# A change to a kernel

A Trainium2 kernel in raw Bass. Each change is traced through the code before it is run; then its result is given, and at the end why.

## The inputs

From the reference program:

~~~python
kernel_name = 'mk_audio_tower_d1_tok_audfeat1024_r4_a3ce44'
~~~

The reference program's inputs, by name, type and shape:

~~~text
x: float32 [64, 2, 4096]
L0_tok_W_embed: float32 [32, 2, 7]
L0_tok_b_embed: float32 [32]
L0_tok_W_proj: float32 [128, 512, 1]
L0_tok_b_proj: float32 [128]
L0_attn_W_in: float32 [256, 1024]
L0_attn_conv_w: float32 [512, 1, 4]
L0_attn_conv_b: float32 [512]
L0_attn_W_xproj: float32 [512, 33]
L0_attn_w_dt: float32 [512]
L0_attn_b_dt: float32 [512]
L0_attn_A_log: float32 [512, 16]
L0_attn_D_param: float32 [512]
L0_attn_W_out: float32 [512, 256]
L0_ffn_w_gate: float32 [256, 8]
L0_ffn_wi: float32 [8, 256, 512]
L0_ffn_wg: float32 [8, 256, 512]
L0_ffn_wo: float32 [8, 512, 256]
~~~

## The kernel

This version passes the check below. Parts that the changes do not touch are left out, as marked.

~~~python
from contextlib import ExitStack
import concourse.bass as bass
from concourse import mybir
ALU = mybir.AluOpType
ACT = mybir.ActivationFunctionType
AX_X = mybir.AxisListType.X
F32 = mybir.dt.float32
BF16 = mybir.dt.bfloat16
I32 = mybir.dt.int32
U32 = mybir.dt.uint32
P = 128
def audio_tower(nc, x, W_embed, b_embed, W_proj, b_proj, W_in, conv_w, conv_b, W_xproj, w_dt, b_dt, A_log,
                D_param, W_out, w_gate, wi, wg, wo, out):
    B, CI, L = x.shape
# ... lines 15 to 17 left out
    DS = W_proj.shape[1] // CM
    C = L // DS
# ... lines 20 to 22 left out
    NCH = DI // P
    NK = C // P
    S = A_log.shape[1]
    TAPS = conv_w.shape[2]
    R = 2 * S + 1
    E = w_gate.shape[1]
    H = wi.shape[2]
    NH = H // P
    GB = 4
    GT = GB * T
# ... lines 33 to 36 left out
    ROW = C + 2
# ... lines 38 to 40 left out
    MW = 2 * NK * H + NH * C
# ... lines 42 to 46 left out
    assert T == P and GT == 512 and C == 256 and NCH == 4 and G % 2 == 0 and S == 16 and H == 512
    rows_dram = nc.dram_tensor("expert_rows", [E * REG + P, ROW], F32).ap()
    ssm_dram = nc.dram_tensor("ssm_rows", [G, R, GT], F32).ap()
    h_dram = nc.dram_tensor("h_saved_rows", [G, P, GB * C], F32).ap()
    with ExitStack() as ctx:
        def sb(name, shape, dt=F32):
            return ctx.enter_context(nc.sbuf_tensor(name, shape, dt))
        def sem(name):
            return ctx.enter_context(nc.semaphore(name))
# ... lines 56 to 59 left out
        w_out_sb = sb("w_out_sb", [P, NCH, C])
# ... lines 61 to 68 left out
        wdt = sb("wdt", [P, NCH])
        bdt = sb("bdt", [P, NCH])
# ... lines 71 to 73 left out
        key_w = sb("key_w", [P, GB, E])
# ... lines 75 to 85 left out
        assert X_AT + 2 * SCN == E * MW
        w_moe = arena[:, :].rearrange("p (e m) -> p e m", e=E)
        delta = sb("delta", [P, NCH, GT])
        soft = sb("soft", [P, NCH, GT])
# ... lines 90 to 95 left out
        draw = sb("draw", [P, GT])
        ssm_sb = sb("ssm_sb", [R, GT])
        hnew = sb("hnew", [P, GB, C])
        hres = sb("hres", [P, GB, C])
        xw = sb("xw", [P, GB, NK, KX])
        xn = sb("xn", [P, GB, C])
        xnt = sb("xnt", [P, NK, GT])
        h2 = sb("h2", [P, GB, C])
        xt = [hres[0:KX, 2 * m:2 * m + 2, :].rearrange("p b c -> p (b c)") for m in range(2)]
        row = sb("row", [P, GB, ROW])
        xn2t = xn[:, :, :].rearrange("p (k b) c -> p k (b c)", k=NK)
        stat = sb("stat", [P, 2, GB, 6])
        mv = sb("mv", [P, 2, GB, 2])
        veps = sb("veps", [P, 2, GB])
        rstd = sb("rstd", [P, 2, GB])
        negm = sb("negm", [P, 2, GB])
        shift = sb("shift", [P, 2, GB])
        lmax = sb("lmax", [P, GB])
# ... lines 114 to 122 stand in the diff
        e_last = z[0:1, 1, 0:KX]
        bp_row = z[0:1, 2, 0:T]
        wp_sb = z[:, 3, :]
        wpt = u[:, 0, :].rearrange("p (j t) -> p j t", j=NJ)
        ne = sb("ne", [1, E])
        ebase = sb("ebase", [P, E])
        jlim = sb("jlim", [1, TOKENS // P])
        tile_no = sb("tile_no", [1, NT])
        cmp1 = z[0:1, 0, 0:E * (TOKENS // P)].rearrange("p (e j) -> p e j", e=E)
# ... lines 132 to 136 left out
        e_of, t_of, r_of, b_of = (hnew[0:1, i, 0:NT] for i in range(4))
# ... lines 138 to 142 left out
        xgt = [xnt[:, i, 0:C] for i in range(2)]
        sg = [xn2t[:, i, :] for i in range(2)]
        act = [z[:, 2 + i, :] for i in range(2)]
        actt = [z[:, i, :] for i in range(2)]
        yt = [hres[:, i, :] for i in range(2)]
        tok_id = [sb(f"tok_id{i}", [P, 1], U32) for i in range(XB)]
        tok_w = [sb(f"tok_w{i}", [P, 1]) for i in range(XB)]
        psum = ctx.enter_context(nc.psum_tensor("psum", [P, 8, 512], F32))
        dA = [psum[:, 2 * i:2 * i + 2, :] for i in range(2)]
# ... lines 152 to 161 stand in the diff
        px, pt = psum[:, 6, :], psum[:, 7, :]
        s_emb = sem("s_emb")
        s_par = sem("s_par")
        s_wts = sem("s_wts")
        s_win = sem("s_win")
        s_band0 = sem("s_band0")
        s_const = sem("s_const")
        s_ctmp = sem("s_ctmp")
        s_zero = sem("s_zero")
# ... lines 171 to 185 left out
        stat1 = sem("stat1")
        stat2 = sem("stat2")
# ... lines 188 to 207 left out
        abs_ready = sem("abs_ready")
# ... lines 209 to 217 left out
        skip_done = sem("skip_done")
        sum_done = sem("sum_done")
        gate_done = sem("gate_done")
        o_full = sem("o_full")
        h2_ready = sem("h2_ready")
        h2_stored = sem("h2_stored")
        row_ready = sem("row_ready")
        t_full = sem("t_full")
        xn2t_ready = sem("xn2t_ready")
# ... lines 227 to 232 stand in the diff
        scattered = sem("scattered")
        second_set = sem("second_set")
        first_set = sem("first_set")
        tok_step = sem("tok_step")
        dv = sem("dv")
        padded = sem("padded")
        w_loaded = sem("w_loaded")
        tab_ready = sem("tab_ready")
        pad_ready = sem("pad_ready")
# ... lines 242 to 247 left out
        silu_ready = sem("silu_ready")
        act_ready = sem("act_ready")
        at_full = sem("at_full")
        actt_ready = sem("actt_ready")
        y_full = sem("y_full")
        y_ready = sem("y_ready")
        added = sem("added")
        N_EMB = 2 + DS + SPC
        N_PAR = 6
# ... lines 257 to 263 stand in the diff
        passed = {name: sem(f"passed_{name}") for name in ("pe", "dve", "pool", "sp", "act")}
        def apart(eng, name):
            eng.sem_inc(passed[name], 1)
        def steps(eng, step, tail):
            step(0, 0, True, True, True, False)
            step(1, 1, False, True, True, False)
            with eng.Fori(2, G - 3, 2) as g:
                step(g, 0, False, False, True, False)
                step(g + 1, 1, False, False, True, False)
# ... lines 273 to 275 left out
        def load_windows(eng, g, batches):
            for b in batches:
                def win(first_row, rows_, cut, width):
                    at0 = first_row * DS - PAD + cut
                    src = x[bass.ds(g * GB + b, 1), :, at0:at0 + width]
                    return bass.AP(tensor=src.tensor, offset=src.offset,
# ... lines 282 to 291 left out
        def _(sp):
# ... lines 293 to 304 left out
            def load_x(g):
                ahead(sp, tx_full, 2 * g)
                apart(sp, "sp")
                load_windows(sp, g, range(GB))
            def save_h(g):
                sp.wait_ge(emb_free, 2 * (g + 1))
                apart(sp, "sp")
                sp.dma_start(h_dram[bass.ds(g, 1), :, :].rearrange("a p c -> (a p) c"),
                             hnew[:, :, :].rearrange("p b c -> p (b c)")).then_inc(h_saved, 16)
            def load_hres(g, saves):
                sp.wait_ge(emb_full, 2 * saves)
                apart(sp, "sp")
                sp.wait_ge(h_saved, 16 * saves)
                apart(sp, "sp")
                sp.dma_start(hres[:, :, :].rearrange("p b c -> p (b c)"),
                             h_dram[bass.ds(g, 1), :, :].rearrange("a p c -> (a p) c")).then_inc(hres_loaded, 16)
            def store_h2(g):
                sp.wait_ge(h2_ready, 2 * g + 2)
                apart(sp, "sp")
                sp.dma_start(out[bass.ds(g * GB, GB), :, :].rearrange("b o l -> o b l"), h2[:, :, :])\
                    .then_inc(h2_stored, 16)
            def spread(dst, g, first, count):
                src = ssm_dram[bass.ds(g, 1), first:first + count, :]
                return sp.dma_start(dst, bass.AP(tensor=src.tensor, offset=src.offset, ap=[[0, P], [1, count * GT]]))
            def share_ssm(g):
                sp.wait_ge(ssm_done, g + 1)
                apart(sp, "sp")
# ... lines 332 to 334 left out
                apart(sp, "sp")
                ahead(sp, relu_ready, NCH * g)
                apart(sp, "sp")
                spread(draw[:, :], g, 0, 1).then_inc(draw_loaded, 16)
                for q in range(NQ):
                    ahead(sp, dbx_ready, UN * (g - 1) + UN - NQ + q + 1)
                    apart(sp, "sp")
                    spread(flat(b_rep[:, q * QN:(q + 1) * QN, :]), g, 1 + q * QN, QN).then_inc(b_loaded[q], 16)
                    ahead(sp, hc_ready, HU * (g - 1) + HU - HC + 2 * q + 2)
                    apart(sp, "sp")
# ... lines 345 to 354 left out
            def step(g, par, first, second, more, last):
                if not first:
                    load_hres(g - 1, min(g + 2, G) if isinstance(g, int) else g + 2)
                if more:
                    load_x(g + 2)
                if not first:
# ... lines 361 to 363 left out
                if more:
# ... lines 365 to 395 left out
            def load_tile(i, k, first):
                if not first:
# ... lines 398 to 409 left out
        def _(pool):
# ... lines 411 to 418 left out
            for dst, src in ((cb, conv_b), (wdt, w_dt), (bdt, b_dt), (dpar, D_param)):
                pool.dma_start(dst[:, :], src.rearrange("(c p) -> p c", p=P), allow_slow_non_contiguous=True)\
# ... lines 421 to 425 left out
            pool.iota(key_w[:, :, :], pattern=[[0, GB], [-1, E]], base=E, channel_multiplier=0,
# ... lines 427 to 437 left out
            def rsqrt(g, which, ready, done):
                pool.wait_ge(ready, g + 1)
                apart(pool, "pool")
                pool.tensor_scalar(veps[:, which, :], mv[:, which, :, 1], EPS, 1.0, ALU.add, ALU.mult)\
                    .then_inc(pow_step[which], 1)
                pool.tensor_scalar(negm[:, which, :], mv[:, which, :, 0], -1.0, 1.0, ALU.mult, ALU.mult)\
                    .then_inc(pow_step[which], 1)
                pool.wait_ge(pow_step[which], 3 * g + 2)
                apart(pool, "pool")
                pool.tensor_tensor(rstd[:, which, :], veps[:, which, :], half[:, :], ALU.pow)\
                    .then_inc(pow_step[which], 1)
                pool.wait_ge(pow_step[which], 3 * g + 3)
                apart(pool, "pool")
                pool.tensor_tensor(shift[:, which, :], negm[:, which, :], rstd[:, which, :], ALU.mult)\
                    .then_inc(done, 1)
            def add_delta(g, c):
# ... lines 454 to 456 left out
                pool.tensor_tensor(delta[:, c, :], delta[:, c, :], soft[:, c, :], ALU.add).then_inc(delta_ready, 1)
            def make_u(g, par, c):
                pool.wait_ge(delta_ready, NCH * g + c + 1)
                ahead(pool, dbx_ready, UN * (g - 1) + NQ * (c + 1))
                pool.tensor_tensor(u[:, c, :], delta[:, c, :], xc[par][:, c, :], ALU.mult).then_inc(u_ready, 1)
            def make_dbx(g, k):
# ... lines 463 to 465 left out
                if c == 0:
                    pool.wait_ge(b_loaded[q], 16 * (g + 1))
                ahead(pool, scan_done, HU * g + 2 * k - 2)
                rep = u[:, c, :].rearrange("p (a t) -> p a t", a=1).broadcast_to([P, QN, GT])
                pool.tensor_tensor(dBx[k % 2], rep, b_rep[:, q * QN:(q + 1) * QN, :], ALU.mult).then_inc(dbx_ready, 1)
            def first_row(g):
                pool.wait_ge(slot_ready, g + 1)
                apart(pool, "pool")
                pool.wait_ge(row_ready, g + 1)
# ... lines 475 to 481 stand in the diff
                pool.tensor_scalar(tokf[:, :], tokf[:, :], float(GT), 1.0, ALU.add, ALU.mult)
# ... lines 483 to 490 stand in the diff
                    apart(pool, "pool")
                for b in (b0, b0 + 1):
                    pool.indirect_dma_start(
                        out=rows_dram[:, :], out_offset=bass.IndirectOffsetOnAxis(ap=slot[:, k, b:b + 1], axis=0),
                        in_=row[:, b, :], in_offset=None).then_inc(scattered, 16)
            def step(g, par, first, second, more, last):
                add_delta(g, 0)
                make_u(g, par, 0)
                for k in range(UN):
                    make_dbx(g, k)
                    if k in (0, 1, 4):
                        c = {0: 1, 1: 2, 4: 3}[k]
                        add_delta(g, c)
                        make_u(g, par, c)
                    if not second:
                        if k == 0:
                            second_row(g - 2)
                        if k in (1, 2):
                            scatter(g - 2, 1, 2 * (k - 1))
# ... lines 510 to 521 stand in the diff
                scatter(g - 1, 1, 2)
                rsqrt(g, 1, stat2, pow2)
                first_row(g)
                scatter(g, 0, 0)
                scatter(g, 0, 2)
                second_row(g)
                scatter(g, 1, 0)
                scatter(g, 1, 2)
            pool.wait_ge(s_const, 9)
            rsqrt(0, 0, stat1, pow1)
            steps(pool, step, tail)
            pool.wait_ge(h2_stored, 16 * G)
            def add_tile(i, k, first):
                pool.wait_ge(y_ready, i + 1)
                if not first:
                    pool.wait_ge(added, 16 * i)
                apart(pool, "pool")
                pool.indirect_dma_start(
                    out=out.rearrange("b o l -> (b o) l"),
                    out_offset=bass.IndirectOffsetOnAxis(ap=tok_id[k][:, 0:1], axis=0), in_=yt[k % 2],
                    in_offset=None, bounds_check=TOKENS - 1, oob_is_err=False, compute_op=ALU.add).then_inc(added, 16)
# ... lines 543 to 548 left out
        def _(actq):
# ... lines 550 to 554 left out
            actq.activation(w_eff[:, :], bank_b[0:KX, 0:T], ACT.Copy).then_inc(s_weffc, 1)
            def evac_xt(g, m):
                actq.wait_ge(tx_full, 2 * g + m + 1)
                if m == 0:
                    ahead(actq, h2_ready, 2 * (g - 2))
                nc.scalar.activation(xt[m], bank_a[0:KX, :], ACT.Copy).then_inc(tx_free, 1)
            def evac_h(g, m):
                actq.wait_ge(emb_full, 2 * g + m + 1)
                if m == 0:
                    ahead(actq, h_saved, 16 * g)
                dst = hnew[:, 2 * m:2 * m + 2, :].rearrange("p b c -> p (b c)")
                nc.scalar.activation(dst, bank_a, ACT.Copy).then_inc(emb_free, 1)
            def norm1(g):
                actq.wait_ge(pow1, g + 1)
                ahead(actq, xnt_full, NK * g)
                ahead(actq, l_full, g - 2)
                for b in range(GB):
                    last = nc.scalar.activation(xn[:, b, :], hnew[:, b, :], ACT.Identity, scale=rstd[:, 0, b:b + 1],
                                                bias=shift[:, 0, b:b + 1])
# ... lines 574 to 577 left out
            def evac_xi(g, c, bank=bank_a):
                actq.wait_ge(xi_full, NCH * g + c + 1)
                ahead(actq, conv_full, NCH * g + c - 1)
                nc.scalar.activation(xi[c % 2][:, :, TAPS - 1:XI], bank.rearrange("p (b t) -> p b t", b=GB), ACT.Copy)\
                    .then_inc(xi_done, 1)
            def evac_conv(g, par, c, bank=bank_a):
                actq.wait_ge(conv_full, NCH * g + c + 1)
                if c == 0:
                    ahead(actq, skip_done, NCH * (g - 1))
                    ahead(actq, u_ready, NCH * (g - 1))
                nc.scalar.activation(xc[par][:, c, :], bank, ACT.Identity, bias=cb[:, c:c + 1]).then_inc(conv_done, 1)
            def silu_x(g, par):
                actq.wait_ge(conv_done, NCH * (g + 1))
                nc.scalar.activation(xc[par], xc[par], ACT.Silu).then_inc(xc_ready, 1)
            def evac_ssm(g):
# ... lines 593 to 608 stand in the diff
                nc.scalar.activation(soft[:, :, :], soft[:, :, :], ACT.Ln, bias=1.0).then_inc(ln_ready, 1)
            def softplus_relu(g, c):
                ahead(actq, u_ready, NCH * (g - 1) + c + 1)
                ahead(actq, dA_ready, HU * (g - 1) + HC * (c + 1))
                nc.scalar.activation(delta[:, c, :], draw[:, :], ACT.Relu, scale=wdt[:, c:c + 1], bias=bdt[:, c:c + 1])\
                    .then_inc(relu_ready, 1)
            def evac_z(g, c):
                actq.wait_ge(z_full, NCH * g + c + 1)
                ahead(actq, gate_done, NCH * (g - 1) + c + 1)
# ... lines 618 to 621 left out
            def exps(g, k):
# ... lines 623 to 625 left out
                ahead(actq, hc_ready, HU * g + k - 1)
# ... lines 627 to 629 left out
                for i in range(2):
# ... lines 631 to 633 left out
                    last = nc.scalar.activation(o, d, ACT.Exp, scale=a_neg[:, c, n:n + 1])
                last.then_inc(dA_ready, 1)
            def norm2(g, part):
                if part == 0:
                    actq.wait_ge(pow2, g + 1)
                    ahead(actq, scattered, 16 * 2 * GB * g)
                for b in (2 * part, 2 * part + 1):
                    last = nc.scalar.activation(row[:, b, 0:C], h2[:, b, :], ACT.Identity, scale=rstd[:, 1, b:b + 1],
                                                bias=shift[:, 1, b:b + 1])
                if part == 1:
                    last.then_inc(row_ready, 1)
            def evac_xn2t(g, k):
                actq.wait_ge(t_full, NK * g + k + 1)
                nc.scalar.activation(xn2t[:, k, :], bank_b, ACT.Copy).then_inc(xn2t_ready, 1)
# ... lines 648 to 653 stand in the diff
                for m in range(2):
                    evac_h(0, m)
                actq.wait_ge(s_par, 16 * N_PAR)
                actq.activation(a_neg[:, :, :], a_neg[:, :, :], ACT.Exp).then_inc(s_aexp, 1)
                norm1(0)
                for k in range(NK):
                    evac_xnt(0, k)
                evac_xi(0, 0, emb_pair[0])
                for c in range(NCH):
                    if c + 1 < NCH:
                        evac_xi(0, c + 1, emb_pair[(c + 1) % 2])
                    evac_conv(0, 0, c, emb_pair[c % 2])
                silu_x(0, 0)
                evac_ssm(0)
                for m in range(2):
# ... lines 669 to 687 stand in the diff
                    if not last:
                        if k == 3:
                            norm1(g + 1)
                        if k in (5, 6):
                            evac_xnt(g + 1, k - 5)
                        if k in (7, 10, 13, 16):
                            evac_xi(g + 1, (k - 7) // 3)
                        if k in (9, 12, 15, 18):
                            evac_conv(g + 1, 1 - par, (k - 9) // 3)
                    if k == 8:
                        silu_z(g)
                    if not first:
                        if k in (12, 13):
# ... lines 701 to 708 stand in the diff
                        if k == 21:
                            evac_ssm(g + 1)
                    if more:
                        if k in (22, 23):
                            evac_xt(g + 2, k - 22)
# ... lines 714 to 735 stand in the diff
            exps(0, 0)
            steps(actq, step, tail)
            def evac_x(i, k):
                actq.wait_ge(xg_turned, i + 1)
                if not (isinstance(i, int) and i < 2):
                    actq.wait_ge(up_full, i - 1)
                nc.scalar.activation(xgt[k % 2], px[:, 0:C], ACT.Copy).then_inc(xgt_ready, 1)
            def silu(i, k):
                actq.wait_ge(gate_full, i + 1)
# ... lines 745 to 747 left out
            def weigh(i, k):
# ... lines 749 to 752 left out
                nc.scalar.activation(yt[k % 2], py[k % 2], ACT.Copy, scale=tok_w[k][:, 0:1]).then_inc(y_ready, 1)
            def tiles(i, first, last):
                for k in range(XB):
# ... lines 756 to 758 left out
                    if not (first and k == 0):
# ... lines 760 to 767 left out
        def _(dve):
            dve.memset(band, 0.0).then_inc(s_band0, 1)
            dve.memset(e_last, 0.0).then_inc(s_band0, 1)
            dve.wait_ge(s_band0, 2)
            dve.memset(e_last[:, KX - 1:KX], 1.0)
            dve.memset(xw[:, :, :, :], 0.0).then_inc(s_band0, 1)
            dve.wait_ge(s_band0, 3)
            dve.memset(xw[:, :, :, KX - 1:KX], 1.0).then_inc(s_zero, 1)
            for i in range(2):
                dve.memset(xi[i][:, :, 0:TAPS - 1], 0.0)
            dve.memset(zeros[:, :], 0.0)
            dve.memset(ones_e[:, :], 1.0).then_inc(s_zero, 1)
# ... lines 780 to 789 stand in the diff
                    ins = nc.vector.bn_aggr(mv[:, which, b, :], stat[:, which, b, :])
                ins.then_inc(ready, 1)
# ... lines 792 to 802 stand in the diff
                    dve.wait_ge(dbx_ready, UN * g + k // 2 + 1)
                h = flat(dA[k % 2])
                src = flat(dBx[(k // 2) % 2][:, 2 * (k % 2):2 * (k % 2) + 2, :])
                nc.vector.tensor_tensor_scan(h, h, src, 0.0, ALU.mult, ALU.add).then_inc(scan_done, 1)
            def times_c(g, k):
                j = k % HC
                dve.wait_ge(scan_done, HU * g + k + 1)
                if k < HC and k % 2 == 0:
                    dve.wait_ge(c_loaded[k // 2], 16 * (g + 1))
                ahead(dve, sum_done, HU * g + k - 1)
                nc.vector.tensor_tensor(flat(hc[k % 2][:, :, :]), flat(dA[k % 2]), flat(c_rep[:, 2 * j:2 * j + 2, :]),
                                        ALU.mult).then_inc(hc_ready, 1)
            def gate_y(g, c):
                dve.wait_ge(sum_done, HU * g + HC * (c + 1))
                if c == 0:
                    dve.wait_ge(z_ready, g + 1)
                    ahead(dve, o_full, 2 * g)
                nc.vector.tensor_tensor(yz[:, c, :], yacc[c % 2], z[:, c, :], ALU.mult).then_inc(gate_done, 1)
            def residual(g, m):
                dve.wait_ge(o_full, 2 * g + m + 1)
                if m == 0:
                    dve.wait_ge(hres_loaded, 16 * (g + 1))
                    ahead(dve, h2_stored, 16 * g)
                    ahead(dve, row_ready, g)
                dst = h2[:, 2 * m:2 * m + 2, :].rearrange("p b c -> p (b c)")
                src = hres[:, 2 * m:2 * m + 2, :].rearrange("p b c -> p (b c)")
                nc.vector.tensor_tensor(dst, bank_b, src, ALU.add).then_inc(h2_ready, 1)
            def after(g, k):
# ... lines 831 to 889 stand in the diff
                dve.wait_ge(s_par, 16 * N_PAR)
                for c in range(NCH):
                    for k in range(TAPS):
# ... lines 893 to 904 stand in the diff
                    if k == 1 and not first:
# ... lines 906 to 936 stand in the diff
            dve.wait_ge(slot_ready, G)
            nc.vector.tensor_copy(pad_at[:, :], counts[0:1, :]).then_inc(pad_ready, 1)
            nc.vector.tensor_tensor(ne[:, :], counts[0:1, :], ebase[0:1, :], ALU.subtract).then_inc(dv, 1)
            dve.wait_ge(dv, base + 1)
            J = TOKENS // P
            ne_b = ne[:, :].rearrange("p (e a) -> p e a", a=1).broadcast_to([1, E, J])
            jl_b = jlim[:, :].rearrange("p (a j) -> p a j", a=1).broadcast_to([1, E, J])
            nc.vector.tensor_tensor(cmp1, ne_b, jl_b, ALU.is_gt).then_inc(dv, 1)
            dve.wait_ge(dv, base + 2)
            nc.vector.tensor_reduce(nt[:, :], cmp1, AX_X, ALU.add).then_inc(dv, 1)
            dve.wait_ge(dv, base + 3)
            nc.vector.tensor_tensor_scan(tend[:, :], ones_e[:, :], nt[:, :], 0.0, ALU.mult, ALU.add).then_inc(dv, 1)
# ... lines 949 to 954 left out
            nc.vector.tensor_reduce(e_of, cmp2, AX_X, ALU.add).then_inc(dv, 1)
            nc.vector.tensor_tensor(cmp3, cmp2, nt_b, ALU.mult).then_inc(dv, 1)
            dve.wait_ge(dv, base + 7)
            nc.vector.tensor_reduce(t_of, cmp3, AX_X, ALU.add).then_inc(dv, 1)
            dve.wait_ge(dv, base + 8)
            nc.vector.tensor_tensor(r_of, tile_no[:, :], t_of, ALU.subtract).then_inc(dv, 1)
            nc.vector.tensor_scalar(b_of, e_of, float(REG), None, ALU.mult).then_inc(dv, 1)
            dve.wait_ge(dv, base + 10)
            nc.vector.scalar_tensor_tensor(out=r_of, in0=r_of, scalar=float(P), in1=b_of,
                                           op0=ALU.mult, op1=ALU.add).then_inc(dv, 1)
# ... lines 965 to 968 left out
            dve.sem_inc(tab_ready, 1)
            def meta(i, k):
# ... lines 971 to 973 left out
                nc.vector.tensor_copy(tok_id[k][:, :], xg[k][:, C:C + 1].bitcast(U32))
                nc.vector.tensor_copy(tok_w[k][:, :], xg[k][:, C + 1:C + 2]).then_inc(meta_ready, 1)
            def gated(i, k):
# ... lines 977 to 980 left out
                nc.vector.tensor_tensor(act[k % 2], pu[k % 2], sg[k % 2], ALU.mult).then_inc(act_ready, 1)
# ... lines 982 to 986 left out
            def tiles(i, first, last):
                for k in range(XB):
                    if not (first and k == 0):
# ... lines 990 to 998 left out
        def _(pe):
# ... lines 1000 to 1006 left out
            for j in range(NJ):
                nc.tensor.matmul(bank_b[0:KX, 0:T], band[:, j, :], wpt[:, j, :], start=(j == 0), stop=False)
            nc.tensor.matmul(bank_b[0:KX, 0:T], e_last, bp_row, start=False, stop=True).then_inc(s_weff, 1)
            pe.wait_ge(s_weffc, 1)
            def turn_x(g, m):
                pe.wait_ge(x_loaded, X_PER * (g + 1))
                if m == 0:
                    ahead(pe, emb_free, 2 * g)
                    ahead(pe, ssm_done, g)
                else:
                    pe.wait_ge(tx_free, 2 * g + 1)
                apart(pe, "pe")
# ... lines 1019 to 1027 left out
            def turn_xn(g, k):
                if k == 0:
                    pe.wait_ge(xn_ready, g + 1)
                    ahead(pe, z_free, NCH * g)
# ... lines 1032 to 1053 left out
            def conv(g, c, part, bank=bank_a):
                if part == 0:
                    pe.wait_ge(xi_done, NCH * g + c + 1)
                dst = bank.rearrange("p (b t) -> p b t", b=GB)
                for k in (2 * part, 2 * part + 1):
                    last = nc.tensor.matmul(dst, diag_cw[:, c, k, :], xi[c % 2][:, :, k:k + T], start=(k == 0),
                                            stop=(k == TAPS - 1))
                if part == 1:
# ... lines 1062 to 1075 left out
            def skip(g, par, c):
                ahead(pe, gate_done, NCH * g + c - 1)
# ... lines 1078 to 1084 left out
            def project_out(g, m, b):
                if m == 0 and b == 0:
                    pe.wait_ge(gate_done, NCH * (g + 1))
                    ahead(pe, slot_ready, g)
# ... lines 1089 to 1091 left out
                for c in range(NCH):
                    last = nc.tensor.matmul(bank_b[:, b * C:(b + 1) * C], yz[:, c, t0:t0 + T], w_out_sb[:, c, :],
# ... lines 1094 to 1096 left out
            def turn_row(g, k):
# ... lines 1098 to 1102 left out
                for b in range(GB):
                    last = nc.tensor.transpose(bank_b[:, b * T:(b + 1) * T], row[:, b, k * P:(k + 1) * P],
                                               ident[:, :])
                last.then_inc(t_full, 1)
            def router(g):
                pe.wait_ge(xn2t_ready, NK * (g + 1))
                for b in range(GB):
                    for k in range(NK):
                        last = nc.tensor.matmul(bank_b[:, b * E:(b + 1) * E], xn2t[:, k, b * T:(b + 1) * T],
                                                w_gate_sb[:, k, :], start=(k == 0), stop=(k == NK - 1))
                last.then_inc(l_full, 1)
            def count(g):
                pe.wait_ge(lsub_ready, g + 1)
                pe.wait_ge(mask_ready, g + 1)
                for b in range(GB + 1):
                    dst = bank_b[:, b * E:(b + 1) * E]
                    if b < GB:
                        last = nc.tensor.matmul(dst, below[:, :], mask[:, b, :], start=True, stop=(b == 0))
                    for b0 in range(b):
                        last = nc.tensor.matmul(dst, ones_bf[:, :], mask[:, b0, :], start=(b == GB and b0 == 0),
# ... lines 1123 to 1146 left out
            def step(g, par, first, second, more, last):
                for k in range(HU):
                    if k < NCH:
                        project_z(g, k, 2 * min(g + 2, G) if isinstance(g, int) else 2 * (g + 2))
                    if k in (4, 5, 6, 7) and not first:
# ... lines 1152 to 1156 left out
                            project_x(g + 1, (k - 7) // 3)
                        if k in (8, 11, 14, 17):
                            conv(g + 1, (k - 8) // 3, 0)
                        if k in (9, 12, 15, 18):
                            conv(g + 1, (k - 9) // 3, 1)
                        if k == 20:
                            x_ssm(g + 1, 1 - par)
                    if not first:
                        if k in (14, 15):
# ... lines 1166 to 1172 stand in the diff
                            turn_x(g + 2, k - 22)
                        if k in (24, 25):
                            embed(g + 2, k - 24)
                    if k % HC == 0:
                        skip(g, par, k // HC)
                    add_state(g, k)
            def tail(g):
                for m in range(2):
                    for b in range(2):
# ... lines 1182 to 1211 left out
            def down(i, k, e):
# ... lines 1213 to 1215 left out
                for q in range(NH):
                    w = w_moe[:, bass.ds(e, 1), 2 * NK * H + q * C:2 * NK * H + (q + 1) * C]\
# ... lines 1218 to 1223 left out
            def tiles(i, first, last):
                e = None
                for k in range(XB):
                    t = i + k
                    e_before = expert(t - 1) if k == 0 and not first else e if k else None
# ... lines 1229 to 1235 left out
                    if not (first and k == 0):
                        turn_act(t - 1, (k - 1) % XB)
                    hidden(t, k, e, NK * H, pu, up_full)
                    if not (first and k == 0):
# ... lines 1240 to 1267 left out
~~~

## The check

Each version is built for the chip and then run in the instruction-level simulator with its race detector on. The run must end, and the outputs must be finite and agree with the reference within bounds. A version can fail by a data race, a semaphore race, a deadlock, NaN or inf, wrong values, a read of memory that it has not written, or a refusal by the build. The simulator fills memory that was never written with NaN and refuses most reads of bytes that still belong to an earlier tile. The race detector takes semaphore waits and drains, with what follows from them, as order. Queue order serves between TensorE's matmuls and transposes, except in the row-tile case below; on another engine it does not order a compute instruction's write after an earlier compute instruction's read, whatever the distance. It also counts as data races, when nothing orders them, two engines on one PSUM bank and 32-partition quadrant, reads included; two matmuls from different row tiles of one tiling mode into one bank and quadrant; and two Pool instructions in which different Q7 cores both read or both write the same 16 partitions, the cores being counted from each operand's start partition. A wait on an engine's compute instruction covers its earlier compute instructions. Most reads of SBUF or PSUM bytes last written under another tensor's name are refused, padding included.

## Change 1, to the kernel above

~~~diff
--- before.py
+++ after.py
@@ -114,9 +114,14 @@
         ex = sb("ex", [P, GB, E])
         esum = sb("esum", [P, GB])
         einv = sb("einv", [P, GB])
-        m1 = sb("m1", [P, 2, GB])
+        second = sb("second", [P, GB])
+        esecond = sb("esecond", [P, GB])
         kmax = sb("kmax", [P, GB])
-        oh = [sb(f"oh{i}", [P, GB, E]) for i in range(2)]
+        oh = sb("oh", [P, 2, GB, E])
+        r_ex, r_key, r_rest, r_eq, r_pos = (sb(name, [P, GB, E])[:, :, :]
+                                            for name in ("r_ex", "r_key", "r_rest", "r_eq", "r_pos"))
+        r_at = sb("r_at", [P, 2, GB, E])[:, :, :, :]
+        r_slot = sb("r_slot", [P, 2, GB])[:, :, :]
         mask = sb("mask", [P, GB, E], BF16)
         slot = sb("slot", [P, 2, GB], U32)
         band = z[:, 0, 0:NJ * KX].rearrange("p (j k) -> p j k", j=NJ)
@@ -152,10 +157,6 @@
         yacc = [psum[:, 4, :], psum[:, 7, :]]
         bank_a, bank_b = psum[:, 5, :], psum[:, 6, :]
         emb_pair = [bank_a, bank_b]
-        def scratch(i):
-            return bank_b[:, (2 + i) * GB * E:(3 + i) * GB * E].rearrange("p (b e) -> p b e", b=GB)
-        r_ex, r_gates, r_key, r_g2, r_oh, r_pos, r_eq = (scratch(i) for i in range(7))
-        r_slot = bank_b[:, 9 * GB * E:9 * GB * E + 2 * GB].rearrange("p (k b) -> p k b", k=2)
         pg = [psum[:, 0, :], psum[:, 1, :]]
         pu = [psum[:, 2, :], psum[:, 3, :]]
         py = [psum[:, 4, 0:C], psum[:, 5, 0:C]]
@@ -227,6 +228,7 @@
         l_full = sem("l_full")
         lsub_ready = sem("lsub_ready")
         lexp_ready = sem("lexp_ready")
+        second_exp = sem("second_exp")
         mask_ready = sem("mask_ready")
         n_full = sem("n_full")
         slot_ready = sem("slot_ready")
@@ -257,7 +259,7 @@
         N_WTS = 3
         N_DIAG = NCH * (TAPS + 1)
         X_PER = 16 * 4 * GB
-        ROUTER = 23
+        ROUTER = 16
         def ahead(eng, s, value):
             if not (isinstance(value, int) and value <= 0):
                 eng.wait_ge(s, value)
@@ -475,7 +477,7 @@
                 apart(pool, "pool")
                 pool.tensor_copy(row[:, :, C:C + 1].bitcast(I32), tokf[:, :].rearrange("p (b a) -> p b a", a=1))\
                     .then_inc(tok_step, 1)
-                pool.tensor_copy(row[:, :, C + 1:C + 2], m1[:, 0, :].rearrange("p (b a) -> p b a", a=1))\
+                pool.tensor_copy(row[:, :, C + 1:C + 2], einv[:, :].rearrange("p (b a) -> p b a", a=1))\
                     .then_inc(first_set, 1)
                 pool.wait_ge(tok_step, g + 1)
                 apart(pool, "pool")
@@ -483,8 +485,10 @@
             def second_row(g):
                 pool.wait_ge(scattered, 16 * (2 * GB * g + GB))
                 apart(pool, "pool")
-                pool.tensor_copy(row[:, :, C + 1:C + 2], m1[:, 1, :].rearrange("p (b a) -> p b a", a=1))\
-                    .then_inc(second_set, 1)
+                pool.wait_ge(second_exp, g + 1)
+                apart(pool, "pool")
+                pool.tensor_tensor(row[:, :, C + 1:C + 2], einv[:, :].rearrange("p (b a) -> p b a", a=1),
+                                   esecond[:, :].rearrange("p (b a) -> p b a", a=1), ALU.mult).then_inc(second_set, 1)
             def scatter(g, k, b0):
                 if b0 == 0:
                     pool.wait_ge((first_set, second_set)[k], g + 1)
@@ -510,12 +514,12 @@
                     if k == 0 and not last:
                         rsqrt(g + 1, 0, stat1, pow1)
                     if not first:
-                        if k == 5:
+                        if k == 6:
                             rsqrt(g - 1, 1, stat2, pow2)
-                        if k == 12:
+                        if k == 14:
                             first_row(g - 1)
-                        if k in (13, 14):
-                            scatter(g - 1, 0, 2 * (k - 13))
+                        if k in (14, 15):
+                            scatter(g - 1, 0, 2 * (k - 14))
             def tail(g):
                 second_row(g - 1)
                 scatter(g - 1, 1, 0)
@@ -593,16 +597,14 @@
                 actq.wait_ge(ssm_full, g + 1)
                 ahead(actq, ssm_stored, 16 * g)
                 nc.scalar.activation(ssm_sb[:, :], bank_a[0:R, :], ACT.Copy).then_inc(ssm_done, 1)
-            def softplus_abs(g, part):
-                if part == 0:
+            def softplus_abs(g, c):
+                if c == 0:
                     actq.wait_ge(draw_loaded, 16 * (g + 1))
                     ahead(actq, delta_ready, NCH * g)
-                for c in (2 * part, 2 * part + 1):
-                    last = nc.scalar.activation(soft[:, c, :], draw[:, :], ACT.Abs, scale=wdt[:, c:c + 1],
-                                                bias=bdt[:, c:c + 1])
-                last.then_inc(abs_ready, 1)
+                nc.scalar.activation(soft[:, c, :], draw[:, :], ACT.Abs, scale=wdt[:, c:c + 1], bias=bdt[:, c:c + 1])\
+                    .then_inc(abs_ready, 1)
             def softplus_exp(g):
-                actq.wait_ge(abs_ready, 2 * g + 2)
+                actq.wait_ge(abs_ready, NCH * (g + 1))
                 nc.scalar.activation(soft[:, :, :], soft[:, :, :], ACT.Exp, scale=-1.0).then_inc(sexp_ready, 1)
             def softplus_ln(g):
                 actq.wait_ge(sexp_ready, g + 1)
@@ -648,6 +650,10 @@
             def router_exp(g):
                 actq.wait_ge(lsub_ready, g + 1)
                 nc.scalar.activation(r_ex, ex[:, :, :], ACT.Exp).then_inc(lexp_ready, 1)
+            def second_gate(g):
+                actq.wait_ge(dv, ROUTER * g + 7)
+                ahead(actq, second_set, g)
+                nc.scalar.activation(esecond[:, :], second[:, :], ACT.Exp).then_inc(second_exp, 1)
             def front():
                 for m in range(2):
                     evac_xt(0, m)
@@ -669,19 +675,18 @@
                     evac_xt(1, m)
                 for m in range(2):
                     evac_h(1, m)
-                softplus_abs(0, 0)
-                softplus_abs(0, 1)
+                for c in range(NCH):
+                    softplus_abs(0, c)
                 softplus_exp(0)
                 softplus_ln(0)
                 for c in range(NCH):
                     softplus_relu(0, c)
             def step(g, par, first, second, more, last):
                 for k in range(HU):
-                    if k == 31 and not last:
-                        softplus_relu(g + 1, 3)
                     if k + 1 < HU:
                         exps(g, k + 1)
                     elif not last:
+                        softplus_relu(g + 1, 3)
                         exps(g + 1, 0)
                     if k < NCH:
                         evac_z(g, k)
@@ -701,8 +706,10 @@
                             norm2(g - 1, k - 12)
                         if k in (14, 15):
                             evac_xn2t(g - 1, k - 14)
-                        if k == 17:
+                        if k == 18:
                             router_exp(g - 1)
+                        if k == 21:
+                            second_gate(g - 1)
                     if not last:
                         if k == 19:
                             silu_x(g + 1, 1 - par)
@@ -714,22 +721,21 @@
                         if k in (24, 25):
                             evac_h(g + 2, k - 24)
                     if not last:
-                        if k in (24, 25):
-                            softplus_abs(g + 1, k - 24)
-                        if k == 26:
+                        if k in (23, 24, 25, 26):
+                            softplus_abs(g + 1, k - 23)
+                        if k == 27:
                             softplus_exp(g + 1)
-                        if k == 27:
+                        if k == 28:
                             softplus_ln(g + 1)
-                            softplus_relu(g + 1, 0)
-                        if k == 28:
-                            softplus_relu(g + 1, 1)
-                            softplus_relu(g + 1, 2)
+                        if k in (26, 29, 30):
+                            softplus_relu(g + 1, (26, 29, 30).index(k))
             def tail(g):
                 norm2(g, 0)
                 norm2(g, 1)
                 evac_xn2t(g, 0)
                 evac_xn2t(g, 1)
                 router_exp(g)
+                second_gate(g)
             actq.wait_ge(s_zero, 2)
             front()
             actq.wait_ge(s_diag, N_DIAG + 1)
@@ -780,10 +786,11 @@
             dve.memset(pad_row[:, :], 0.0).then_inc(s_band0, 1)
             dve.wait_ge(s_band0, 4)
             dve.memset(pad_row[:, C:C + 1].bitcast(I32), TOKENS).then_inc(s_set, 1)
-            def stats(g, which, src, ready):
+            def stats(which, src):
                 for b in range(GB):
                     ins = nc.vector.bn_stats(stat[:, which, b, :], src[:, b, :])
                 ins.then_inc(stat_step[which], 1)
+            def aggregate(g, which, ready):
                 dve.wait_ge(stat_step[which], g + 1)
                 apart(dve, "dve")
                 for b in range(GB):
@@ -792,11 +799,11 @@
             def stats1(g):
                 dve.wait_ge(emb_free, 2 * (g + 1))
                 ahead(dve, pow1, g)
-                stats(g, 0, hnew, stat1)
+                stats(0, hnew)
             def stats2(g):
                 dve.wait_ge(h2_ready, 2 * g + 2)
                 ahead(dve, pow2, g)
-                stats(g, 1, h2, stat2)
+                stats(1, h2)
             def scan(g, k):
                 dve.wait_ge(dA_ready, HU * g + k + 1)
                 if k % 2 == 0:
@@ -831,59 +838,68 @@
                 dve.wait_ge(dv, ROUTER * g + k)
             def bc(ap):
                 return ap.rearrange("p (b a) -> p b a", a=1).broadcast_to([P, GB, E])
-            def router_a(g):
+            def router_max(g):
                 dve.wait_ge(l_full, g + 1)
                 logits = bank_b[:, 0:GB * E].rearrange("p (b e) -> p b e", b=GB)
                 nc.vector.tensor_reduce(lmax[:, :], logits, AX_X, ALU.max).then_inc(dv, 1)
+            def router_sub(g):
                 after(g, 1)
+                logits = bank_b[:, 0:GB * E].rearrange("p (b e) -> p b e", b=GB)
                 nc.vector.tensor_tensor(ex[:, :, :], logits, bc(lmax[:, :]), ALU.subtract).then_inc(lsub_ready, 1)
-            def router_b(g, part):
-                if part == 0:
-                    dve.wait_ge(lexp_ready, g + 1)
-                    nc.vector.tensor_reduce(esum[:, :], r_ex, AX_X, ALU.add).then_inc(dv, 1)
-                    after(g, 2)
-                    nc.vector.reciprocal(einv[:, :], esum[:, :]).then_inc(dv, 1)
-                    after(g, 3)
-                    nc.vector.tensor_tensor(r_gates, r_ex, bc(einv[:, :]), ALU.mult).then_inc(dv, 1)
-                    ahead(dve, second_set, g)
-                if part in (1, 2):
-                    k, src, n = ((0, r_gates, 4), (1, r_g2, 10))[part - 1]
-                    after(g, n)
-                    nc.vector.tensor_reduce(m1[:, k, :], src, AX_X, ALU.max).then_inc(dv, 1)
-                    after(g, n + 1)
-                    nc.vector.tensor_tensor(r_eq, src, bc(m1[:, k, :]), ALU.is_equal).then_inc(dv, 1)
-                    after(g, n + 2)
-                    nc.vector.tensor_tensor(r_key, r_eq, key_w[:, :, :], ALU.mult).then_inc(dv, 1)
-                    after(g, n + 3)
-                    nc.vector.tensor_reduce(kmax[:, :], r_key, AX_X, ALU.max).then_inc(dv, 1)
-                    after(g, n + 4)
-                    nc.vector.tensor_tensor(oh[k][:, :, :], r_key, bc(kmax[:, :]), ALU.is_equal).then_inc(dv, 1)
-                if part == 1:
-                    after(g, 9)
-                    nc.vector.scalar_tensor_tensor(out=r_g2, in0=oh[0][:, :, :], scalar=-2.0,
-                                                   in1=r_gates, op0=ALU.mult, op1=ALU.add).then_inc(dv, 1)
-                if part == 2:
-                    nc.vector.tensor_tensor(r_oh, r_key, bc(kmax[:, :]), ALU.is_equal).then_inc(dv, 1)
-                    after(g, 16)
-                    nc.vector.tensor_tensor(mask[:, :, :], r_oh, oh[0][:, :, :], ALU.add).then_inc(mask_ready, 1)
-            def router_c(g):
+            def first_keys(g):
+                dve.wait_ge(lsub_ready, g + 1)
+                nc.vector.scalar_tensor_tensor(out=r_key, in0=ex[:, :, :], scalar=0.0, in1=key_w[:, :, :],
+                                               op0=ALU.is_ge, op1=ALU.mult).then_inc(dv, 1)
+            def largest_key(g, n):
+                after(g, n)
+                nc.vector.tensor_reduce(kmax[:, :], r_key, AX_X, ALU.max).then_inc(dv, 1)
+            def one_hot(g, n, k):
+                after(g, n)
+                nc.vector.tensor_tensor(oh[:, k, :, :], r_key, bc(kmax[:, :]), ALU.is_equal).then_inc(dv, 1)
+            def without_first(g):
+                after(g, 4)
+                nc.vector.scalar_tensor_tensor(out=r_rest, in0=oh[:, 0, :, :], scalar=-1.0e30, in1=ex[:, :, :],
+                                               op0=ALU.mult, op1=ALU.add).then_inc(dv, 1)
+            def exp_sum(g):
+                dve.wait_ge(lexp_ready, g + 1)
+                nc.vector.tensor_reduce(esum[:, :], r_ex, AX_X, ALU.add).then_inc(dv, 1)
+            def second_max(g):
+                after(g, 5)
+                ahead(dve, second_exp, g)
+                nc.vector.tensor_reduce(second[:, :], r_rest, AX_X, ALU.max).then_inc(dv, 1)
+            def exp_inverse(g):
+                after(g, 6)
+                ahead(dve, second_set, g)
+                nc.vector.reciprocal(einv[:, :], esum[:, :]).then_inc(dv, 1)
+            def second_equal(g):
+                after(g, 7)
+                nc.vector.tensor_tensor(r_eq, r_rest, bc(second[:, :]), ALU.is_equal).then_inc(dv, 1)
+            def second_keys(g):
+                after(g, 9)
+                nc.vector.tensor_tensor(r_key, r_eq, key_w[:, :, :], ALU.mult).then_inc(dv, 1)
+            def both_masks(g):
+                after(g, 12)
+                nc.vector.tensor_tensor(mask[:, :, :], oh[:, 0, :, :], oh[:, 1, :, :], ALU.add).then_inc(mask_ready, 1)
+            def positions(g):
                 dve.wait_ge(n_full, g + 1)
                 earlier = bank_b[:, 0:GB * E].rearrange("p (b e) -> p b e", b=GB)
                 cb_ = counts[:, :].rearrange("p (a e) -> p a e", a=1).broadcast_to([P, GB, E])
                 nc.vector.tensor_tensor(r_pos, earlier, cb_, ALU.add).then_inc(dv, 1)
-                after(g, 17)
+            def new_counts(g):
+                after(g, 13)
                 nc.vector.tensor_tensor(counts[:, :], bank_b[:, GB * E:(GB + 1) * E], counts[:, :], ALU.add)\
                     .then_inc(dv, 1)
-                n = 18
+            def chosen_positions(g):
+                after(g, 14)
                 for k in range(2):
-                    nc.vector.tensor_tensor(r_eq, r_pos, oh[k][:, :, :], ALU.mult).then_inc(dv, 1)
-                    after(g, n + 1)
-                    nc.vector.tensor_reduce(r_slot[:, k, :], r_eq, AX_X, ALU.add).then_inc(dv, 1)
-                    n += 2
-                    after(g, n)
+                    last = nc.vector.tensor_tensor(r_at[:, k, :, :], r_pos, oh[:, k, :, :], ALU.mult)
+                last.then_inc(dv, 1)
+            def slots(g):
+                after(g, 15)
+                nc.vector.tensor_reduce(r_slot, r_at, AX_X, ALU.add).then_inc(dv, 1)
+            def slots_out(g):
+                after(g, 16)
                 nc.vector.tensor_copy(slot[:, :, :], r_slot).then_inc(slot_ready, 1)
-                nc.vector.sem_inc(dv, 1)
-                assert n + 1 == ROUTER
             def front():
                 dve.wait_ge(s_const, 9)
                 dve.tensor_copy(counts[:, :], ebase[:, :]).then_inc(s_diag, 1)
@@ -893,12 +909,14 @@
                         dve.tensor_scalar(diag_cw[:, c, k, :], ident[:, :], cw[:, c, k:k + 1], None, ALU.mult)\
                             .then_inc(s_diag, 1)
                 stats1(0)
+                aggregate(0, 0, stat1)
                 dve.wait_ge(s_aexp, 1)
                 dve.tensor_scalar(a_neg[:, :, :], a_neg[:, :, :], -1.0, None, ALU.mult)
                 for c in range(NCH):
                     dve.tensor_scalar(diag_d[:, c, :], ident[:, :], dpar[:, c:c + 1], None, ALU.mult).then_inc(s_diag, 1)
                 dve.wait_ge(s_diag, N_DIAG + 1)
                 stats1(1)
+                aggregate(1, 0, stat1)
             def step(g, par, first, second, more, last):
                 for k in range(HU):
                     scan(g, k)
@@ -906,31 +924,81 @@
                         gate_y(g - 1, NCH - 1)
                     if k in (11, 19, 27):
                         gate_y(g, (k - 11) // HC)
+                    if not first:
+                        if k == 8:
+                            residual(g - 1, 1)
+                        if k == 10:
+                            aggregate(g - 1, 1, stat2)
+                        if k == 17:
+                            router_max(g - 1)
+                        if k == 18:
+                            first_keys(g - 1)
+                        if k == 19:
+                            one_hot(g - 1, 3, 0)
+                        if k == 20:
+                            second_max(g - 1)
+                            exp_inverse(g - 1)
+                        if k == 21:
+                            second_keys(g - 1)
+                        if k == 22:
+                            one_hot(g - 1, 11, 1)
+                        if k == 24:
+                            positions(g - 1)
+                        if k == 25:
+                            slots(g - 1)
+                    if k == 30 and more:
+                        aggregate(g + 2, 0, stat1)
                     times_c(g, k)
                     if not first:
-                        if k == 6:
+                        if k == 5:
                             residual(g - 1, 0)
                         if k == 9:
-                            residual(g - 1, 1)
                             stats2(g - 1)
                         if k == 17:
-                            router_a(g - 1)
-                        if k in (19, 20):
-                            for part in ((0, 1), (2,))[k - 19]:
-                                router_b(g - 1, part)
+                            router_sub(g - 1)
+                        if k == 18:
+                            largest_key(g - 1, 2)
+                        if k == 19:
+                            without_first(g - 1)
+                            exp_sum(g - 1)
+                        if k == 20:
+                            second_equal(g - 1)
+                        if k == 21:
+                            largest_key(g - 1, 10)
                         if k == 22:
-                            router_c(g - 1)
-                    if k == 28 and more:
+                            both_masks(g - 1)
+                        if k == 24:
+                            new_counts(g - 1)
+                            chosen_positions(g - 1)
+                        if k == 25:
+                            slots_out(g - 1)
+                    if k == 29 and more:
                         stats1(g + 2)
             def tail(g):
                 gate_y(g, NCH - 1)
                 residual(g, 0)
                 residual(g, 1)
                 stats2(g)
-                router_a(g)
-                for part in range(3):
-                    router_b(g, part)
-                router_c(g)
+                aggregate(g, 1, stat2)
+                router_max(g)
+                router_sub(g)
+                first_keys(g)
+                largest_key(g, 2)
+                one_hot(g, 3, 0)
+                without_first(g)
+                exp_sum(g)
+                second_max(g)
+                exp_inverse(g)
+                second_equal(g)
+                second_keys(g)
+                largest_key(g, 10)
+                one_hot(g, 11, 1)
+                both_masks(g)
+                positions(g)
+                new_counts(g)
+                chosen_positions(g)
+                slots(g)
+                slots_out(g)
             front()
             steps(dve, step, tail)
             base = ROUTER * G
@@ -1166,7 +1234,7 @@
                             turn_row(g - 1, k - 14)
                         if k == 16:
                             router(g - 1)
-                        if k == 21:
+                        if k == 23:
                             count(g - 1)
                     if more:
                         if k in (22, 23):
~~~

### Trace

**1. Inventory, in diff order.**
- Buffers: `m1` becomes `second`, `esecond`. `oh` becomes one tensor. `r_ex, r_key, r_rest, r_eq, r_pos, r_at, r_slot` are in SBUF. The scratch in `bank_b` (bank 6) goes.
- Semaphores: `second_exp` is new; `ROUTER` goes from 23 to 16.
- Pool: `first_row` copies `einv`; `second_row` multiplies `einv` by `esecond`. `rsqrt` moves to k=6, `first_row` to 14, the scatters to 14 and 15.
- ACT: `softplus_abs` runs per channel group at k=23..26, exp at 27, ln at 28, relu at 26, 29, 30, 31. `router_exp` is at 18, `second_gate` at 21.
- DVE: `stats` is split from `aggregate`. The router becomes small functions at k=17..25. Residuals are at k=5 and 8, `stats1` at 29.
- PE: `count` moves from 21 to 23.

**2. Does the `dv` count close?** Issue order in the loop: max 1, first_keys 2, largest 3, one_hot 4, without_first 5, exp_sum 6, second_max 7, inverse 8, equal 9, keys 10, largest 11, one_hot 12, positions 13, new_counts 14, chosen 15, slots 16. `router_sub`, `both_masks` and `slots_out` increment other semaphores. Total 16 = `ROUTER`. The tail has the same order. Waits 1, 2, 3, 4, 5, 6, 7, 9, 10, 11, 12, 13, 14, 15, 16 each name the producer. After the loop `base = 16*G`, and `wait_ge(dv, base + 1)` follows the `ne` increment.

**3. Arithmetic.** `ex` is logit minus maximum, exactly 0 at the maximum, so `is_ge 0.0` times `key_w` gives E−e there. The largest key picks the first index. `r_rest` adds −1e30 at that index and −0 elsewhere, leaving the others exact. The first weight is exp(0)/sum = `einv`; the second is `esecond*einv`. Both equal the old softmax gates up to rounding, and no infinity arises.

**4. Reuse of the new buffers across groups.**
- `einv`: `exp_inverse(g)` waits `second_set >= g`, which is `second_row(g-1)`. `first_row(g-1)` is earlier on Pool, so its read is covered.
- `second`: `ahead(dve, second_exp, g)` covers ACT's read for g−1; `after(g, 5)` covers DVE's own.
- `esecond`: `second_gate(g)` waits `second_set >= g`; `second_row(g)` waits `second_exp >= g+1`.
- `r_ex`: `router_exp(g)` waits `lsub_ready >= g+1`, later on DVE than `exp_sum(g-1)`.
- `ex`: `router_sub(g)` overwrites what ACT read for g−1; `exp_sum(g-1)` waited `lexp_ready`.
- `r_slot`: `slots_out(g-1)` has no `dv` increment. Can `slots(g)` overtake its read? `after(g, 15)` waits on a later DVE instruction, which covers it.
- `lmax`: `after(g-1, ...)` waits up to 16 and `lsub_ready` come before the write.
- `slot`: `slots_out(g)` writes what the scatters of g−1 read. `norm2(g)` waits `scattered >= 128*g`, then row_ready, transposes, router and `l_full` lead to DVE.

**5. Bank 6.** The logits are read by `router_max` and `router_sub`. `count` waits `lsub_ready` and `mask_ready` before overwriting. DVE reads after `n_full`; `project_out` waits `slot_ready`. ACT no longer writes this bank in the router. `positions` and `new_counts` have one PSUM input each. Removing the scratch removes accesses rather than adding any.

**6. Can the router schedule deadlock?** Take step g=2, router for group 1. PE issues `router` at k=16 before `add_state(16)`; DVE's maximum at 17 needs only that. `router_sub` follows `times_c(17)`. ACT k=18 starts with `exps(19)`, needing `hc_ready` 64+18, which is `times_c(17)`, and `evac_conv`, whose last matmuls PE issues at k=18 after `add_state(17)`. DVE waits `lexp_ready` after `times_c(19)`, so it is reachable. `second_gate(1)` at ACT k=21 needs `dv` 16+7 from DVE k=20 and `second_set >= 1` from Pool's k=0 `second_row(0)`. `count` at PE k=23 needs the mask from DVE k=22. PE k=22 has `turn_x`, which needs `ssm_done` from ACT k=21, after that gate. `positions` at DVE k=24 then finds `n_full`. No cycle.

**7. Pool.** After `make_dbx(g, 6)` it waits `stat2`, aggregated at DVE k=10. `scan(10)` uses product 5 and `scan(12)` product 6, both already issued. At k=14 it waits `slot_ready` from DVE k=25; `make_dbx(14)` waits `scan_done` 26, and scans 26 and 27 use product 13. Product 14 precedes the wait. Product 15 is needed at scan 30 only. In the tail `second_row(G-2)` comes first, so `second_gate(G-1)` and `exp_inverse(G-1)` are released.

**8. Residual and statistics.** PE issues `project_out` for m=0 at k=4 and 5, before `add_state(5)`; the residual after `times_c(5)` can be met. The m=1 half is issued by k=7, and `residual(g-1, 1)` stands before `times_c(8)`. The line with the m=1 wait is left out and unchanged. Does the split leave `stat` unprotected? `stats1(g)` waits `pow1 >= g`, and that Pool work waited the previous `stat1`. `stats1(g+2)` at k=29 needs `evac_h` from ACT k=24 and 25, then `aggregate` waits `stat_step`. In `front` both pairs stay adjacent.

**9. Softplus.** Four increments per group match `NCH * (g + 1)`. The first abs waits `draw_loaded`; the source of that chain is `evac_ssm` at ACT k=21, ahead of k=23. `softplus_relu(g+1, 0)` at k=26 only reads `draw` and writes `delta[:, 0]`; it waits `u_ready` and `dA_ready` 32g+8. Relu 3 at k=31 needs `dA_ready` 32g+32, issued at k=30, and comes before `exps(g+1, 0)`. `draw` is reloaded only after all four relu increments, which also cover the earlier abs reads.

**10. Legality and space.** The old scratch needed 9·4·E+8 ≤ 512 columns, so E ≤ 14. At E=8 growth is about 1 KB per partition. The SBUF total cannot be formed from the printed lines. Pool works in SBUF from partition 0. Step parameters named `second` shadow only inside `step`; the helper functions use the tensor. Left-out post-loop lines cannot be checked for old names.

**11. Weighing.** No fault was found. The riskiest new access is Pool's late read of `einv` in `second_row`, up to a step after it is made; `ahead(dve, second_set, g)` in `exp_inverse` closes it. Remaining risk is SBUF space and unseen lines. The forecast is a pass.

Verdict before the run: it passes the check (chance of passing: 87 in 100).

### Result

The version passed the check. It also gave the right result on a Trainium2 chip.

## Why change 1 passed

A near version failed with a data race:

~~~text
PsumBankConflict: PSUM bank conflict (core 0): Activation WRITE(psum) and the earlier DVE READ(psum) both use PSUM bank 6, partitions 0-31, and nothing orders them: the earlier instruction is DVE instruction #181 and engine Activation is only synchronized with DVE instructions through #174.
Prior Instruction I-4207 : DVE TensorTensor wait:S[dv]>=3 out=[dt.float32@oh_set:[[64, 128], [1, 32]]] in=[dt.float32@psum_set+3168:[[4096, 128], [1, 32]], dt.float32@kmax_set:[[4, 128], [1, 4], [0, 8]]] op=AluOpType.is_equal  update:S[dv]++1
[cut]
~~~

From that version to this one:

~~~diff
--- before.py
+++ after.py
@@ -119,4 +119,8 @@
         kmax = sb("kmax", [P, GB])
         oh = sb("oh", [P, 2, GB, E])
+        r_ex, r_key, r_rest, r_eq, r_pos = (sb(name, [P, GB, E])[:, :, :]
+                                            for name in ("r_ex", "r_key", "r_rest", "r_eq", "r_pos"))
+        r_at = sb("r_at", [P, 2, GB, E])[:, :, :, :]
+        r_slot = sb("r_slot", [P, 2, GB])[:, :, :]
         mask = sb("mask", [P, GB, E], BF16)
         slot = sb("slot", [P, 2, GB], U32)
@@ -154,9 +158,4 @@
         bank_a, bank_b = psum[:, 5, :], psum[:, 6, :]
         emb_pair = [bank_a, bank_b]
-        def scratch(i):
-            return bank_b[:, (2 + i) * GB * E:(3 + i) * GB * E].rearrange("p (b e) -> p b e", b=GB)
-        r_ex, r_key, r_rest, r_eq, r_pos = (scratch(i) for i in range(5))
-        r_at = bank_b[:, 7 * GB * E:9 * GB * E].rearrange("p (k b e) -> p k b e", k=2, b=GB)
-        r_slot = bank_b[:, 9 * GB * E:9 * GB * E + 2 * GB].rearrange("p (k b) -> p k b", k=2)
         pg = [psum[:, 0, :], psum[:, 1, :]]
         pu = [psum[:, 2, :], psum[:, 3, :]]
~~~

The place that could most easily have broken is bank 6 during the softmax. `router_exp` waits only for `lsub_ready`. After `router_sub`, DVE goes straight on with `first_keys`, `largest_key` and `one_hot`, and first waits for `lexp_ready` in `exp_sum`.

The near version kept the scratch in `bank_b`. Its named read is `psum_set+3168`: bank 6 starts at 3072, and 96 is `scratch(1)`, `r_key`, with `GB * E` = 32. With `wait:S[dv]>=3` and output `oh_set`, this is `one_hot(0, 3, 0)`. The message cuts the Activation instruction; it is likely `router_exp(0)` writing `r_ex`, `scratch(0)`, ordered only through `lsub_ready`. Different columns do not help, since the rule counts bank and quadrant. The message applies that rule, and the Trainium skill's PSUM page states it for the chip.

Here `sb` puts every router temporary in SBUF. `router_exp` then reads `ex` and writes `r_ex`, both outside PSUM, so the bank and quadrant rule does not apply; DVE only reads `ex` beside it and waits `lexp_ready` before it reads `r_ex`, so the overlap is harmless.

The kernel before the change also had bank 6 scratch. There, `router_b` began with `dve.wait_ge(lexp_ready, g + 1)`, so no DVE access to the bank ran beside the exponential.

The trace in hindsight. Step 5 decided it: "ACT no longer writes this bank in the router", although it did not name the DVE reads that now run beside `router_exp`.

Step 7 is false in "Product 15 is needed at scan 30 only": `k // 2` gives product 15 for scans 30 and 31. Step 9 is false in "only reads `draw`": the activation also takes `wdt` and `bdt`. Step 2 is false in "each name the producer": `after(g, 13)` in `new_counts` waits for the instruction that reads `counts`, and `after(g, 14)` in `chosen_positions` names `new_counts`, while the producer of `r_pos` is `positions`, number 13, which that wait also covers. None of these changes a conclusion.

Steps 8 and 10 rested partly on left-out lines: the m=1 wait, the SBUF total and the code after the loop. The passing build and check settle the space doubt and show no fault there; the chip result was right too.

To carry over. When a change lets DVE work start before an ACT step that it used to wait for, list every PSUM bank and quadrant both touch in that window, scratch in different columns included.
